# A change to a kernel

A Trainium2 kernel in raw Bass. Each change is traced through the code before it is run; then its result is given, and at the end why.

## The inputs

From the reference program:

~~~python
kernel_name = 'mk_gnn_preln_d1_gnn_r32_8821ce'
_drawn_inputs = setup_inputs
def setup_inputs(seed: int=0):
    np.random.seed(seed)
    _w = jnp.asarray
    def _rec_inputs():
        import jax
        import jax.numpy as jnp
        _gk = jax.random.key(seed)
        x = -0.000202 + 1 * jax.random.normal(jax.random.fold_in(_gk, 1), (50000, 128), jnp.float32)
        src = jax.random.randint(jax.random.fold_in(_gk, 2), (25000,), 0, 50000, jnp.int32)
        dst = jnp.minimum((50000 * jax.random.uniform(jax.random.fold_in(_gk, 3), (25000,)) ** 2.0).astype(jnp.int32), 49999)
        _o = jnp.argsort(dst, stable=True)
        src = src[_o]
        dst = dst[_o]
        edge_attr_32 = 0.000196303 + 1.00016 * jax.random.normal(jax.random.fold_in(_gk, 11), (25000, 32), jnp.float32)
        return (x, src, dst, edge_attr_32)
    x, src, dst, edge_attr_32 = _rec_inputs()
    def _L0_gnn_setup():
        import jax, jax.numpy as jnp
        import numpy as np
        N = 50000
        E = 25000
        NODE_DIM = 128
        EDGE_DIM = 32
        HIDDEN = 128
        def _linear_params(key, fan_in, fan_out):
            kw, kb = jax.random.split(key)
            bound = 1.0 / np.sqrt(fan_in)
            W = jax.random.uniform(kw, (fan_in, fan_out), minval=-bound, maxval=bound, dtype=jnp.float32)
            b = jax.random.uniform(kb, (fan_out,), minval=-bound, maxval=bound, dtype=jnp.float32)
            return (W, b)
        key = jax.random.key(seed)
        ks = jax.random.split(key, 7)
        h = jax.random.normal(ks[0], (N, NODE_DIM), dtype=jnp.float32)
        edge_index = jax.random.randint(ks[1], (2, E), 0, N, dtype=jnp.int64)
        edge_attr = jax.random.normal(ks[2], (E, EDGE_DIM), dtype=jnp.float32)
        Wm1, bm1 = _linear_params(ks[3], 2 * NODE_DIM + EDGE_DIM, HIDDEN)
        Wm2, bm2 = _linear_params(ks[4], HIDDEN, HIDDEN)
        Wu1, bu1 = _linear_params(ks[5], NODE_DIM + HIDDEN, HIDDEN)
        Wu2, bu2 = _linear_params(ks[6], HIDDEN, NODE_DIM)
        return {'h': h, 'edge_attr': edge_attr, 'Wm1': Wm1, 'bm1': bm1, 'Wm2': Wm2, 'bm2': bm2, 'Wu1': Wu1, 'bu1': bu1, 'Wu2': Wu2, 'bu2': bu2, 'edge_index': edge_index}
    _L0_gnn_all = _L0_gnn_setup()
    _L0_gnn_in = {k: v for k, v in _L0_gnn_all.items() if k in ('Wm1', 'bm1', 'Wm2', 'bm2', 'Wu1', 'bu1', 'Wu2', 'bu2')}
    del _L0_gnn_all
    return {'x': x, 'src': src, 'dst': dst, 'edge_attr_32': edge_attr_32, 'L0_gnn_Wm1': _L0_gnn_in['Wm1'], 'L0_gnn_bm1': _L0_gnn_in['bm1'], 'L0_gnn_Wm2': _L0_gnn_in['Wm2'], 'L0_gnn_bm2': _L0_gnn_in['bm2'], 'L0_gnn_Wu1': _L0_gnn_in['Wu1'], 'L0_gnn_bu1': _L0_gnn_in['bu1'], 'L0_gnn_Wu2': _L0_gnn_in['Wu2'], 'L0_gnn_bu2': _L0_gnn_in['bu2']}
def setup_inputs(seed=0):
    import zlib
    import numpy as np
    out = dict(_drawn_inputs(seed))
    spreads = {}
    factors = {'edge_attr_32': 8.0,
     'L0_gnn_Wm1': 6.792,
     'L0_gnn_bm1': 25.389,
     'L0_gnn_Wm2': 4.96,
     'L0_gnn_bm2': 33.164,
     'L0_gnn_bu1': 6.228,
     'L0_gnn_bu2': 4.107}
    for name, (base, spread) in spreads.items():
        noise = np.random.default_rng([zlib.crc32(name.encode()), seed]).standard_normal(out[name].shape)
        drawn = base * np.exp(spread * noise) if base else spread * noise
        out[name] = jnp.asarray(drawn.astype(out[name].dtype))
    for name, factor in factors.items():
        out[name] = (out[name] * factor).astype(out[name].dtype)
    return out
~~~

## The kernel

This version passes the check below. Parts that the changes do not touch are left out, as marked.

~~~python
from contextlib import ExitStack
import numpy as np
import concourse.bass as bass
from concourse import mybir
F32 = mybir.dt.float32
F32R = mybir.dt.float32r
I32 = mybir.dt.int32
ALU = mybir.AluOpType
ACT = mybir.ActivationFunctionType
AX_X = mybir.AxisListType.X
P = 128
N, E, D, DE = 50000, 25000, 128, 32
W = 4 * P
STEPS = -(-E // W)
ET = 4 * STEPS
SPARE = 3
GROUPS = -(-N // W)
LAST = N - W
NEW = (GROUPS - 1) * W
EPS = 1e-5
STAT = 10
TABLE = 18
AHEAD = 3
assert GROUPS == 2 * STEPS and (NEW - LAST) % 4 == 0
def run_steps(eng, total, first, last, unroll, body):
    first, last = -(-first // unroll) * unroll, last // unroll * unroll
    for s in range(first):
        body(s, s % unroll, s // unroll)
    with eng.Fori(first // unroll, last // unroll) as use:
        for slot in range(unroll):
            body(use * unroll + slot, slot, use)
    for s in range(last, total):
        body(s, s % unroll, s // unroll)
def at_least(s, k):
    return not isinstance(s, int) or s >= k
def below(s, k):
    return not isinstance(s, int) or s < k
def build(nc, x, ends, dst_rows, dst_cols, edge_t, wm1, bm1, wm2, bm2, wu1, bu1, wu2, bu2, out):
    with ExitStack() as ctx:
        def sb(name, shape, dt=F32, on=ctx):
            return on.enter_context(nc.sbuf_tensor(name, shape, dt))
        def ps(name, shape, dt=F32):
            return ctx.enter_context(nc.psum_tensor(name, shape, dt))
        def sem(name):
            return ctx.enter_context(nc.semaphore(name))
        hu_d = nc.dram_tensor("hu_scratch", (GROUPS, P, W), F32).ap()
        xh_d = nc.dram_tensor("xh_scratch", (GROUPS, P, W), F32).ap()
        ext_d = nc.dram_tensor("extremes_scratch", (2, ET), F32).ap()
        rng_d = nc.dram_tensor("ranges_scratch", (GROUPS, 2), I32).ap()
        w_src, w_dst, w_msg = sb("w_src", [P, D]), sb("w_dst", [P, D]), sb("w_msg", [P, D])
        w_edge = sb("w_edge", [DE, D])
        w_uh, w_ua, w_out = sb("w_uh", [P, D]), sb("w_ua", [P, D]), sb("w_out", [P, D])
        b_m1, b_m2, b_u1 = sb("b_m1", [P, 1]), sb("b_m2", [P, 1]), sb("b_u1", [P, 1])
        b_out = sb("b_out", [P, W])
        dst_f = sb("dst_f", [P, ET + SPARE])
        node = sb("node", [P, W])
        minus_base = sb("minus_base", [P, GROUPS])
        place, ones = sb("place", [P, 4]), sb("ones", [P, 1])
        ranges = sb("ranges", [1, GROUPS * 2], I32)
        msgs = sb("msgs", [P, ET + SPARE, D])
        hu_i, xh_i = sb("hu_i", [P, 4, W]), sb("xh_i", [P, 4, W])
        ht = sb("ht", [P, 2, 4, W])
        xh_o = sb("xh_o", [P, 2, 2, W])
        banks = [ps(f"bank{i}", [P, W]) for i in range(8)]
        s_w = sem("weights_loaded")
        s_idx = sem("indices_loaded")
        s_cst = sem("constants_made")
        s_pre = sem("table_steps")
        s_ext = sem("extremes_moved")
        s_rng = sem("ranges_moved")
        s_xn = [sem(f"nodes_loaded{i}") for i in range(4)]
        s_ed = [sem(f"edges_loaded{i}") for i in range(4)]
        s_xg = [sem(f"ends_gathered{i}") for i in range(4)]
        s_last = [sem(f"last_ends_gathered{t}") for t in range(8)]
        s_made = sem("gathers_issued")
        s_stat = sem("stat")
        s_sd = sem("sd_ready")
        s_zv = sem("z_by_vector")
        s_za = sem("z_by_scalar")
        s_xs, s_xh = sem("x_and_h_summed"), sem("xh_ready")
        s_tre, s_trn = sem("ends_transposed"), sem("nodes_transposed")
        s_hte, s_htn = sem("ht_of_ends_ready"), sem("ht_of_nodes_ready")
        s_hus, s_hu = sem("wh_summed"), sem("wh_ready")
        s_m1, s_m2, s_msg = sem("m1_summed"), sem("m2_summed"), sem("msg_summed")
        s_m1t, s_m2t, s_msgs = sem("m1t_ready"), sem("m2t_ready"), sem("msgs_ready")
        s_sto = [sem(f"scratch_stored{i}") for i in range(2)]
        s_ldh = [sem(f"hu_loaded{i}") for i in range(4)]
        s_ldx = [sem(f"xh_loaded{i}") for i in range(4)]
        s_hot, s_hot_x = sem("first_onehots_ready"), sem("more_onehots_ready")
        s_hot_a, s_hot_v = sem("last_onehots_by_scalar"), sem("last_onehots_by_vector")
        s_rel, s_dist, s_one = sem("places_in_group_ready"), sem("distances_ready"), sem("ones_made")
        s_hi, s_hi_x = sem("high_parts_ready"), sem("more_high_parts_ready")
        s_lo, s_lo_x = sem("low_parts_ready"), sem("more_low_parts_ready")
        s_used = [sem(f"further_tiles_used{i}") for i in range(2)]
        s_agg = sem("u_summed")
        s_pre_u = sem("pre_u_ready")
        s_ut = sem("u_ready")
        s_o = sem("out_summed")
        s_fin = sem("out_ready")
        s_out = [sem(f"out_stored{i}") for i in range(4)]
        def load_hu(sp, g, slot):
            sp.dma_start(hu_i[:, slot, :], hu_d[g]).then_inc(s_ldh[slot], 16)
        def load_xh(sp, g, slot):
            sp.dma_start(xh_i[:, slot, :], xh_d[g]).then_inc(s_ldx[slot], 16)
        with ExitStack() as one:
            xg = sb("xg", [P, 4, 8, D], on=one)
            xn = sb("xn", [P, 4, 8, D], on=one)
            zn = sb("zn", [P, 2, 8, D], on=one)
            edge = sb("edge", [DE, 4, W], on=one)
            ident = sb("ident", [P, P], on=one)
            ends_all = sb("ends_all", [P, STEPS, 8], I32, on=one)
            dst_i = sb("dst_i", [P, ET + SPARE], I32, on=one)
            minus_i = sb("minus_i", [P, GROUPS], I32, on=one)
            rows_i = sb("rows_i", [ET // 2, 2, P], I32, on=one)
            ext = sb("ext", [ET // 2, 2, 2], on=one)
            base_i = sb("base_i", [GROUPS, 1], I32, on=one)
            first, last = sb("first", [GROUPS, 1], on=one), sb("last", [GROUPS, 1], on=one)
            lo_f, hi_f = sb("lo_f", [GROUPS, 1], on=one), sb("hi_f", [GROUPS, 1], on=one)
            rng_i = sb("rng_i", [GROUPS, 2], I32, on=one)
# ... lines 120 to 136 left out
            def load_nodes(eng, s, slot):
                if below(s, STEPS - 1):
                    eng.dma_start(xn[:, slot].rearrange("p (h j) d -> p h (j d)", h=2),
                                  x[bass.ds(s * 2 * W, 2 * W), :].rearrange("(h p j) d -> p h (j d)", h=2, p=P)
                                  ).then_inc(s_xn[slot], 16)
                else:
                    for h, row in enumerate((s * 2 * W, LAST)):
                        eng.dma_start(xn[:, slot, 4 * h:4 * h + 4],
                                      x[row:row + W, :].rearrange("(p j) d -> p j d", p=P)).then_inc(s_xn[slot], 16)
            def load_edges(eng, s, slot):
                eng.dma_start(edge[:, slot], edge_t[:, bass.ds(s * W, W)]).then_inc(s_ed[slot], 16)
            def store_hu(eng, s, half):
                eng.wait_ge(s_htn, 2 * (s + 1))
                eng.wait_ge(s_hu, 2 * (s + 1))
                eng.dma_start(hu_d[bass.ds(2 * s, 2)].rearrange("g p f -> p g f"), ht[:, half, 2:4]
                              ).then_inc(s_sto[half], 16)
            def store_xh(eng, s, half):
                eng.wait_ge(s_xh, 2 * (s + 1))
                eng.dma_start(xh_d[bass.ds(2 * s, 2)].rearrange("g p f -> p g f"), xh_o[:, half]
                              ).then_inc(s_sto[half], 16)
            def sync_1(sp):
                sp.dma_start(ends_all[:], ends).then_inc(s_idx, 16)
                sp.dma_start(rows_i[:], dst_rows).then_inc(s_ext, 16)
                load_nodes(sp, 0, 0)
                sp.dma_start(dst_i[:], dst_cols).then_inc(s_ext, 16)
                sp.dma_start(b_m1[:], bm1).then_inc(s_w, 16)
                sp.dma_start(b_m2[:], bm2).then_inc(s_w, 16)
                sp.dma_start(b_u1[:], bu1).then_inc(s_w, 16)
                sp.wait_ge(s_pre, 3)
                for a in range(2):
                    sp.dma_start(ext_d[a].rearrange("(q k) -> q k", k=2), ext[:, a, :]).then_inc(s_ext, 16)
                load_nodes(sp, 1, 1)
                load_edges(sp, 0, 0)
                sp.wait_ge(s_ext, 64)
                for a in range(2):
                    sp.dma_start(ext_all[:, a, :], ext_d[a].partition_broadcast(P)).then_inc(s_ext, 16)
                for to, of in ((w_src, wm1[0:D]), (w_dst, wm1[D:2 * D]), (w_edge, wm1[2 * D:2 * D + DE]), (w_msg, wm2),
                               (w_ua, wu1[D:2 * D])):
                    sp.dma_start(to[:], of).then_inc(s_w, 16)
                load_edges(sp, 1, 1)
                load_nodes(sp, 2, 2)
                load_edges(sp, 2, 2)
                load_nodes(sp, 3, 3)
                load_edges(sp, 3, 3)
                for to, of in ((w_uh, wu1[0:D]), (w_out, wu2), (b_out, bu2)):
                    sp.dma_start(to[:], of).then_inc(s_w, 16)
                sp.wait_ge(s_pre, TABLE)
                sp.dma_start(rng_d, rng_i[:]).then_inc(s_rng, 16)
                sp.wait_ge(s_rng, 16)
                sp.dma_start(ranges[:], rng_d.rearrange("(o g) c -> o (g c)", o=1)).then_inc(s_rng, 16)
                for half in range(2):
                    sp.wait_ge(s_sto[half], 32)
                for t in range(8):
                    sp.wait_ge(s_last[t], 16)
                for g in range(4):
                    load_hu(sp, g, g)
                    load_xh(sp, g, g)
                store_hu(sp, STEPS - 1, (STEPS - 1) % 2)
                store_xh(sp, STEPS - 1, (STEPS - 1) % 2)
            def gpsimd_1(pool):
                pool.iota(base_i[:], [[0, 1]], base=0, channel_multiplier=W).then_inc(s_cst, 1)
                pool.iota(up_i, [[1, ET]], base=1, channel_multiplier=0).then_inc(s_cst, 1)
                pool.iota(down_i, [[-1, ET]], base=ET, channel_multiplier=0).then_inc(s_cst, 1)
                pool.iota(node_i, [[1, 4], [4, P]], base=0, channel_multiplier=0).then_inc(s_cst, 1)
                pool.iota(minus_i[:], [[-W, GROUPS]], base=0, channel_multiplier=0).then_inc(s_cst, 1)
                pool.memset(ident[:], 0.0).then_inc(s_cst, 1)
                pool.memset(msgs[:, ET:, :], 0.0).then_inc(s_cst, 1)
                pool.memset(eps[:], EPS).then_inc(s_cst, 1)
                pool.wait_ge(s_idx, 16)
                for s in range(STEPS):
                    slot, use = s % 4, s // 4
                    if s >= 4:
                        pool.wait_ge(s_tre, 2 * (s - 3))
                    for t in range(8):
                        n = 8 * s + t
                        if n >= AHEAD:
                            pool.wait_ge(s_made, n - AHEAD + 1)
                        pool.indirect_dma_start(
                            xg[:, slot, t, :], None, x,
                            bass.IndirectOffsetOnAxis(ap=ends_all[:, s, t:t + 1], axis=0), engine_sem=s_made
                            ).then_inc(s_xg[slot] if s < STEPS - 1 else s_last[t], 16)
                    if s == 0:
                        pool.wait_ge(s_cst, 6)
                        pool.affine_select(out=ident[:], in_=ident[:], compare_op=ALU.not_equal, fill=1.0, base=0,
                                           pattern=[[-1, P]], channel_multiplier=1).then_inc(s_cst, 1)
# ... lines 222 to 248 left out
            def vector_1(dve):
                steps = [0]
                def did(ins, wait=True):
                    steps[0] += 1
                    ins.then_inc(s_pre, 1)
                    if wait:
                        dve.wait_ge(s_pre, steps[0])
                start_table(dve, did)
                def stat_of_nodes(s, slot, t):
                    return dve.bn_stats(bn[:, slot % 2, 8 + t, :], xn[:, slot, t, :])
                def stat_of_ends(s, slot, use):
                    if below(s, STEPS - 1):
                        dve.wait_ge(s_xg[slot], 128 * use + 128)
                    for t in range(8):
                        if not below(s, STEPS - 1):
                            dve.wait_ge(s_last[t], 16)
                        ins = dve.bn_stats(bn[:, (slot + 1) % 2, t, :], xg[:, slot, t, :])
                    ins.then_inc(s_stat, 1)
                def statistics(s, slot, between):
                    half = slot % 2
# ... lines 269 to 272 left out
                    dve.wait_ge(s_stat, STAT * s + 1)
                    dve.tensor_tensor(pair[:, of], bn[:, half, of, 1:3], bn[:, half, of, 4:6], ALU.add).then_inc(s_stat, 1)
                    dve.tensor_tensor(diff[:, of], bn[:, half, of, 1], bn[:, half, of, 4], ALU.subtract
                                      ).then_inc(s_stat, 1)
# ... lines 277 to 282 left out
                    dve.scalar_tensor_tensor(out=var[:, of], in0=pair[:, of, 1], scalar=1.0 / D, in1=sq[:, of], op0=ALU.mult,
                                             op1=ALU.add).then_inc(s_stat, 1)
                    for i in range(2, 6):
                        between(i)
# ... lines 287 to 306 left out
                def x_plus_h(s, slot, h):
                    half = slot % 2
                    dve.tensor_tensor(xh_o[:, half, h, :].rearrange("p (j d) -> p j d", j=4),
                                      zn[:, half, 4 * h:4 * h + 4, :], xn[:, slot, 4 * h:4 * h + 4, :], ALU.add
                                      ).then_inc(s_xs, 1)
                def add_b_out(s, slot, h):
                    dve.wait_ge(s_xs, 2 * s + h + 1)
                    dve.tensor_tensor(xh_o[:, slot % 2, h, :], xh_o[:, slot % 2, h, :], b_out[:], ALU.add
                                      ).then_inc(s_xh, 1)
                def normalise(s, slot):
                    dve.wait_ge(s_stat, STAT * (s + 2))
                    half = (slot + 1) % 2
                    for t in range(8):
                        ins = dve.tensor_scalar(xg[:, slot, t, :], xg[:, slot, t, :], rstd[:, half, t:t + 1],
                                                shift[:, half, t:t + 1], ALU.mult, ALU.add)
                        if t % 4 == 3:
                            ins.then_inc(s_zv, 1)
                def body(s, slot, use):
                    prev, after = (slot - 1) % 4, (slot + 1) % 4
                    if not at_least(s, 1):
                        dve.wait_ge(s_xn[0], 16)
                        for t in range(8):
                            ins = stat_of_nodes(0, 0, t)
                        ins.then_inc(s_stat, 1)
                        finish_table(dve, did)
                        assert steps[0] == TABLE
                    if below(s, STEPS - 1):
                        dve.wait_ge(s_xn[after], 16 * (use + (slot == 3)) + (16 if below(s, STEPS - 2) else 32))
                    def between(i):
                        if i < 8 and below(s, STEPS - 1):
                            stat_of_nodes(s + 1, after, i)
                        if i == 8 and at_least(s, 1):
                            dve.wait_ge(s_za, 2 * s)
                            if at_least(s, 3):
                                dve.wait_ge(s_sto[prev % 2], 64 * use + 32 * ((slot - 1) // 2))
                        if i in (8, 9) and at_least(s, 1):
                            x_plus_h(s - 1, prev, i - 8)
                        if i >= 10 and at_least(s, 1):
                            if not at_least(s, 2):
                                dve.wait_ge(s_w, 16 * 11)
                            add_b_out(s - 1, prev, i - 10)
                    def nothing(i):
                        pass
                    statistics(s, slot, between if below(s, STEPS) else nothing)
                    if at_least(s, 1):
                        normalise(s - 1, prev)
                    if not below(s, STEPS):
                        for i in range(8, 12):
                            between(i)
                    if below(s, STEPS):
                        stat_of_ends(s, slot, use)
                run_steps(dve, STEPS + 1, 4, STEPS - 2, 4, body)
            def scalar_1(act):
                act.wait_ge(s_w, 16 * 11)
                act.wait_ge(s_cst, 8)
                def body(s, slot, use):
                    has_nodes, has_ends = below(s, STEPS), at_least(s, 1) and below(s, STEPS + 1)
                    has_msg = at_least(s, 2)
                    prev = (slot - 1) % 4
                    def normalise(tiles):
                        for t in tiles:
                            ins = act.activation(zn[:, slot % 2, t - 8, :], xn[:, slot, t - 8, :], ACT.Relu,
                                                 bias=shift[:, slot % 2, t:t + 1], scale=rstd[:, slot % 2, t:t + 1])
                        ins.then_inc(s_za, 1)
                    def relu_ends():
                        for q in range(2):
                            act.wait_ge(s_tre, 2 * (s - 1) + q + 1)
                            act.activation(ht[:, prev % 2, q, :], p_tr[q][:], ACT.Relu).then_inc(s_hte, 1)
                    def relu_nodes():
                        for q in range(2):
                            act.wait_ge(s_trn, 2 * s + q + 1)
                            act.activation(ht[:, slot % 2, 2 + q, :], p_tr[2 + q][:], ACT.Relu).then_inc(s_htn, 1)
                    def w_h(s, half, n):
                        act.wait_ge(s_hus, 2 * s + n + 1)
                        act.activation(ht[:, half, 2 + n, :], p_hu[:], ACT.Identity, bias=b_u1[:]).then_inc(s_hu, 1)
                    def m1t_of():
                        act.wait_ge(s_m1, s - 1)
                        act.activation(m1t[:], p_m1[:], ACT.Relu, bias=b_m1[:]).then_inc(s_m1t, 1)
                    def m2t_of():
                        act.wait_ge(s_m2, s - 1)
                        act.activation(m2t[:], p_m2[:], ACT.Relu, bias=b_m2[:]).then_inc(s_m2t, 1)
                    def msgs_of():
                        act.wait_ge(s_msg, s - 1)
                        act.activation(msgs[:, bass.ds(4 * (s - 2), 4), :], p_msg[:].rearrange("p (j d) -> p j d", j=4),
                                       ACT.Copy).then_inc(s_msgs, 1)
# ... lines 392 to 394 left out
                    if at_least(s, 3) and below(s, STEPS - 1):
                        act.wait_ge(s_m1, s - 2)
                        load_edges(act, s + 1, (slot + 1) % 4)
                    if at_least(s, 2) and below(s, STEPS + 1):
                        if not below(s, STEPS):
                            w_h(s - 2, slot % 2, 1)
                    if below(s, STEPS + 1):
                        of = slice(0 if at_least(s, 1) else 8, 16 if has_nodes else 8)
                        act.wait_ge(s_stat, STAT * s + 5)
                        act.activation(sd[:, of], var[:, of], ACT.Sqrt, bias=eps[:]).then_inc(s_sd, 1)
                    if at_least(s, 2) and has_nodes:
                        w_h(s - 2, slot % 2, 1)
# ... lines 407 to 434 left out
            def tensor_1(pe):
                pe.wait_ge(s_w, 16 * 11)
                pe.wait_ge(s_cst, 9)
                def transposes_of_ends(s, slot):
                    for q in range(2):
                        pe.wait_ge(s_zv, 2 * s + q + 1)
                        if at_least(s, 1):
                            pe.wait_ge(s_hte, 2 * (s - 1) + q + 1)
                        for j in range(4):
                            ins = pe.transpose(p_tr[q][:, j * P:(j + 1) * P], xg[:, slot, 4 * q + j, :], ident[:])
                        ins.then_inc(s_tre, 1)
                def transposes_of_nodes(s, slot):
                    for q in range(2):
                        pe.wait_ge(s_za, 2 * s + q + 1)
                        if at_least(s, 1):
                            pe.wait_ge(s_htn, 2 * (s - 1) + q + 1)
                        for j in range(4):
                            ins = pe.transpose(p_tr[2 + q][:, j * P:(j + 1) * P], zn[:, slot % 2, 4 * q + j, :], ident[:])
                        ins.then_inc(s_trn, 1)
                def w_h(s, slot, n):
                    pe.wait_ge(s_htn, 2 * s + 1 + n)
                    if n or at_least(s, 1):
                        pe.wait_ge(s_hu, 2 * s + n)
                    pe.matmul(p_hu[:], w_uh[:], ht[:, slot % 2, 2 + n, :], start=True, stop=True).then_inc(s_hus, 1)
                def m1_of(s, slot, use):
                    pe.wait_ge(s_ed[slot], 16 * use + 16)
                    if at_least(s, 1):
                        pe.wait_ge(s_m1t, s)
                    pe.matmul(p_m1[:], w_edge[:], edge[:, slot, :], start=True, stop=False)
                    pe.wait_ge(s_hte, 2 * s + 1)
                    pe.matmul(p_m1[:], w_src[:], ht[:, slot % 2, 0, :], start=False, stop=False)
                    pe.wait_ge(s_hte, 2 * s + 2)
                    pe.matmul(p_m1[:], w_dst[:], ht[:, slot % 2, 1, :], start=False, stop=True).then_inc(s_m1, 1)
                def m2_of(s):
                    pe.wait_ge(s_m1t, s + 1)
                    pe.matmul(p_m2[:], w_msg[:], m1t[:], start=True, stop=True).then_inc(s_m2, 1)
                def msg_of(s):
                    pe.wait_ge(s_m2t, s + 1)
                    if at_least(s, 1):
                        pe.wait_ge(s_msgs, s)
                    for j in range(4):
                        ins = pe.matmul(p_msg[:, j * D:(j + 1) * D], m2t[:, j * P:(j + 1) * P], w_ua[:],
                                        start=True, stop=True)
                    ins.then_inc(s_msg, 1)
                def body(s, slot, use):
                    prev, prev2 = (slot - 1) % 4, (slot - 2) % 4
                    has_msg, has_ends = at_least(s, 2), at_least(s, 1) and below(s, STEPS + 1)
                    if has_msg:
                        m1_of(s - 2, prev2, use - (slot < 2))
                    if has_ends:
                        w_h(s - 1, prev, 0)
                    if has_msg:
                        m2_of(s - 2)
                    if has_ends:
                        w_h(s - 1, prev, 1)
                    if has_ends and below(s, STEPS):
                        transposes_of_ends(s - 1, prev)
                    if has_msg:
                        msg_of(s - 2)
                    if has_ends and not below(s, STEPS):
                        transposes_of_ends(s - 1, prev)
                    if below(s, STEPS):
                        transposes_of_nodes(s, slot)
                run_steps(pe, STEPS + 2, 4, STEPS - 1, 4, body)
        with ExitStack() as two:
            hot = sb("hot", [P, 16, W], F32R, on=two)
            high, low = sb("high", [P, 16, D], F32R, on=two), sb("low", [P, 16, D], F32R, on=two)
            u_t = sb("u_t", [P, 2, W], on=two)
            dist = sb("dist", [P, W], on=two)
            out_o = xh_o[:].rearrange("p a b w -> p (a b) w")
            p_agg, p_out = banks[0:4], banks[4:8]
            def sync_2(sp):
                for half in range(2):
                    sp.wait_ge(s_sto[half], 32 * ((STEPS + 1 - half) // 2))
                def store(g, slot):
                    sp.wait_ge(s_fin, g + 1)
                    if below(g, GROUPS - 1):
                        rows, of = out[bass.ds(g * W, W), :], out_o[:, slot, :]
                    else:
                        rows, of = out[NEW:N, :], out_o[(NEW - LAST) // 4:P, slot, :]
                    sp.dma_start(rows.rearrange("(p j) d -> p (j d)", j=4), of).then_inc(s_out[slot], 16)
                def body(g, slot, use):
                    if at_least(g, 3) and below(g, GROUPS - 1):
                        sp.wait_ge(s_ut, g - 2)
                        load_hu(sp, g + 1, (slot + 1) % 4)
                    if below(g, GROUPS) and at_least(g, 4):
                        sp.wait_ge(s_fin, g - 3)
                        load_xh(sp, g, slot)
                    if at_least(g, 4):
                        store(g - 4, slot)
                run_steps(sp, GROUPS + 4, 4, GROUPS, 4, body)
                for slot in range(4):
                    sp.wait_ge(s_out[slot], 16 * len(range(slot, GROUPS, 4)))
            class EdgeTiles:
                def __init__(self, eng, name):
                    self.eng = eng
                    self.regs = [eng.alloc_register(f"{name}_range{i}") for i in range(8)]
                    self.count = eng.alloc_register(f"{name}_count")
                    eng.reg_mov(self.count, 0)
                    self.in_pair = [eng.alloc_register(f"{name}_in_pair{i}") for i in range(2)]
                    for count in self.in_pair:
                        eng.reg_mov(count, 1)
                def up_to(self):
                    self.eng.reg_add(self.count, self.count, 1)
                    return self.eng.snap(self.count, min_val=1, max_val=GROUPS * ET)
                def wait_for_slot(self, pair):
                    count = self.in_pair[pair]
                    self.eng.wait_ge(s_used[pair], self.eng.snap(count, min_val=1, max_val=GROUPS * ET))
                    self.eng.reg_add(count, count, 1)
                def visit(self, g, slot, regular, more, before=None):
                    eng = self.eng
                    if slot == 0:
                        n = 8 if below(g, GROUPS - 3) else 2 * (GROUPS - g)
                        eng.load(self.regs[0:n], ranges[0:1, bass.ds(g * 2, n)])
                    lo = eng.snap(self.regs[2 * slot], min_val=0, max_val=ET - 2)
                    hi = eng.snap(self.regs[2 * slot + 1], min_val=2, max_val=ET)
                    if before is not None:
                        before(lo + 1)
                    regular(lo, 2 * slot, 0)
                    with eng.If(hi > lo + 2):
                        more(lo + 2, 8 + slot, None)
                        with eng.If(hi > lo + 3):
                            with eng.Fori(lo + 3, hi, 4) as k:
                                more(k, 12, 0)
                                more(k + 1, 13, 0)
                                with eng.If(hi > k + 2):
                                    more(k + 2, 14, 1)
                                    more(k + 3, 15, 1)
                    regular(lo + 1, 2 * slot + 1, 1)
            def gpsimd_2(pool):
                pool.wait_ge(s_pre, TABLE)
                pool.wait_ge(s_rng, 32)
                tiles = EdgeTiles(pool, "pool")
                def body(g, slot, use):
                    def part(k, at):
                        return pool.tensor_tensor(low[:, at, :], msgs[:, k, :], high[:, at, :].bitcast(F32), ALU.subtract)
                    def regular(k, at, n):
                        pool.wait_ge(s_hi, 2 * g + n + 1)
                        part(k, at).then_inc(s_lo, 1)
                    def more(k, at, pair):
                        pool.wait_ge(s_hi_x, tiles.up_to())
                        part(k, at).then_inc(s_lo_x, 1)
                    def place_of(k):
                        if slot < 3:
                            if at_least(g, 4):
                                pool.wait_ge(s_dist, 3 * use + slot - 2)
                            pool.tensor_tensor(place[:, slot:slot + 1], dst_f[:, bass.ds(k, 1)],
                                               minus_base[:, bass.ds(g, 1)], ALU.add).then_inc(s_rel, 1)
                    if not at_least(g, 1):
                        pool.memset(ones[:], 1.0).then_inc(s_one, 1)
                    tiles.visit(g, slot, regular, more, place_of)
                run_steps(pool, GROUPS, 4, GROUPS, 4, body)
            def vector_2(dve):
                dve.wait_ge(s_tre, 2 * STEPS)
                dve.wait_ge(s_rng, 32)
                tiles = EdgeTiles(dve, "dve")
                def onehots(g, slot):
                    def onehot(k, at):
                        return dve.tensor_scalar(hot[:, at, :], node[:], dst_f[:, bass.ds(k, 1)],
                                                 minus_base[:, bass.ds(g, 1)], ALU.subtract, ALU.is_equal)
                    def regular(k, at, n):
                        if n == 0:
                            onehot(k, at).then_inc(s_hot, 1)
                        elif slot == 3:
                            onehot(k, at).then_inc(s_hot_v, 1)
                    def more(k, at, pair):
                        if pair is not None:
                            tiles.wait_for_slot(pair)
                        tiles.up_to()
                        onehot(k, at).then_inc(s_hot_x, 1)
                    if at_least(g, 4):
                        dve.wait_ge(s_agg, g - 3)
                    tiles.visit(g, slot, regular, more)
                def add_w_h(g, slot, use):
                    dve.wait_ge(s_agg, g + 1)
                    dve.wait_ge(s_ldh[slot], 16 * use + 16)
                    dve.tensor_tensor(hu_i[:, slot, :], p_agg[slot][:], hu_i[:, slot, :], ALU.add).then_inc(s_pre_u, 1)
                def finish(g, slot, use):
                    dve.wait_ge(s_o, g + 1)
                    dve.wait_ge(s_ldx[slot], 16 * use + 16)
                    if at_least(g, 4):
                        dve.wait_ge(s_out[slot], 16 * use)
                    elif not at_least(g, 1):
                        for half in range(2):
                            dve.wait_ge(s_sto[half], 32 * ((STEPS + 1 - half) // 2))
                    dve.tensor_tensor(out_o[:, slot, :], p_out[slot][:], xh_i[:, slot, :], ALU.add).then_inc(s_fin, 1)
                def body(g, slot, use):
                    if below(g, GROUPS):
                        onehots(g, slot)
                    if at_least(g, 2) and below(g, GROUPS + 2):
                        add_w_h(g - 2, (slot - 2) % 4, use - (slot < 2))
                    if at_least(g, 4):
                        finish(g - 4, slot, use - 1)
                run_steps(dve, GROUPS + 4, 8, GROUPS, 4, body)
            def scalar_2(act):
                act.wait_ge(s_trn, 2 * STEPS)
                act.wait_ge(s_xs, 2 * STEPS)
                act.wait_ge(s_rng, 32)
                act.wait_ge(s_msgs, STEPS)
                tiles = EdgeTiles(act, "act")
                def high_parts(g, slot, use):
                    def part(k, at):
                        return act.activation(high[:, at, :], msgs[:, k, :], ACT.Copy)
                    def regular(k, at, n):
                        count = 3 * use + slot + 1
                        if n == 1 and slot < 3:
                            act.wait_ge(s_rel, count)
                            if at_least(g, 1):
                                act.wait_ge(s_hot_a, count - 1)
                            act.activation(dist[:], node[:], ACT.Abs, bias=place[:, slot:slot + 1], scale=-1.0
                                           ).then_inc(s_dist, 1)
                        part(k, at).then_inc(s_hi, 1)
                        if n == 1 and slot < 3:
                            act.wait_ge(s_dist, count)
                            if not at_least(g, 1):
                                act.wait_ge(s_one, 1)
                            act.activation(hot[:, at, :], dist[:], ACT.Relu, bias=ones[:], scale=-1.0
                                           ).then_inc(s_hot_a, 1)
                    def more(k, at, pair):
                        if pair is not None:
                            tiles.wait_for_slot(pair)
                        tiles.up_to()
                        part(k, at).then_inc(s_hi_x, 1)
                    if at_least(g, 4):
                        act.wait_ge(s_agg, g - 3)
                    tiles.visit(g, slot, regular, more)
                def u_of(g, slot):
                    act.wait_ge(s_pre_u, g + 1)
                    if at_least(g, 2):
                        act.wait_ge(s_o, g - 1)
                    act.activation(u_t[:, slot % 2, :], hu_i[:, slot, :], ACT.Relu).then_inc(s_ut, 1)
                def body(g, slot, use):
                    if below(g, GROUPS):
                        high_parts(g, slot, use)
                    if at_least(g, 2):
                        u_of(g - 2, (slot - 2) % 4)
                run_steps(act, GROUPS + 2, 4, GROUPS, 4, body)
            def tensor_2(pe):
                pe.wait_ge(s_rng, 32)
                tiles = EdgeTiles(pe, "pe")
                for pair in range(2):
                    pe.matmul(p_out[0][:, 0:D], w_out[:], w_out[:], start=True, stop=True).then_inc(s_used[pair], 2)
                def sums(g, slot, use):
                    to = p_agg[slot][:]
                    def add(at, stop, start=False):
                        pe.matmul(to, low[:, at, :], hot[:, at, :], start=start, stop=False, skip_group_check=True)
                        return pe.matmul(to, high[:, at, :], hot[:, at, :], start=False, stop=stop,
                                         skip_group_check=True)
                    def regular(k, at, n):
                        if n == 0:
                            pe.wait_ge(s_hot, g + 1)
                        elif slot < 3:
                            pe.wait_ge(s_hot_a, 3 * use + slot + 1)
                        else:
                            pe.wait_ge(s_hot_v, use + 1)
                        pe.wait_ge(s_lo, 2 * g + n + 1)
                        ins = add(at, n == 1, n == 0)
                        if n == 1:
                            ins.then_inc(s_agg, 1)
                    def more(k, at, pair):
                        count = tiles.up_to()
                        pe.wait_ge(s_hot_x, count)
                        pe.wait_ge(s_lo_x, count)
                        ins = add(at, False)
                        if pair is not None:
                            ins.then_inc(s_used[pair], 1)
                    if at_least(g, 4):
                        pe.wait_ge(s_pre_u, g - 3)
                    tiles.visit(g, slot, regular, more)
                def outs(g, slot):
                    to = p_out[slot]
                    if at_least(g, 4):
                        pe.wait_ge(s_fin, g - 3)
                    pe.wait_ge(s_ut, g + 1)
                    for j in range(4):
                        ins = pe.matmul(to[:, j * D:(j + 1) * D], u_t[:, slot % 2, j * P:(j + 1) * P],
                                        w_out[:], start=True, stop=True)
                    ins.then_inc(s_o, 1)
                def body(g, slot, use):
                    if at_least(g, 3):
                        outs(g - 3, (slot - 3) % 4)
                    if below(g, GROUPS):
                        sums(g, slot, use)
                run_steps(pe, GROUPS + 3, 8, GROUPS, 4, body)
            def both(first, second):
                def program(eng):
                    first(eng)
                    second(eng)
                return program
            with nc.Block() as block:
                block.sync(both(sync_1, sync_2))
# ... lines 726 to 729 left out
def kernel(**inputs):
# ... lines 731 to 739 left out
    def get(name):
        return np.asarray(inputs["L0_gnn_" + name])
# ... lines 742 to 749 left out
    args = [nc.dram_tensor(k, v.shape, mybir.dt.from_np(v.dtype), kind="ExternalInput").ap() for k, v in arrays.items()]
    out = nc.dram_tensor("out", (N, D), F32, kind="ExternalOutput").ap()
# ... lines 752 to 754 left out
~~~

## The check

Each version is built for the chip and then run in the instruction-level simulator with its race detector on. The run must end, and the outputs must be finite and agree with the reference within bounds. A version can fail by a data race, a semaphore race, a deadlock, NaN or inf, wrong values, a read of memory that it has not written, or a refusal by the build. The simulator fills memory that was never written with NaN and refuses most reads of bytes that still belong to an earlier tile.

## Change 1, to the kernel above

~~~diff
--- before.py
+++ after.py
@@ -43,8 +43,7 @@
             return ctx.enter_context(nc.psum_tensor(name, shape, dt))
         def sem(name):
             return ctx.enter_context(nc.semaphore(name))
-        hu_d = nc.dram_tensor("hu_scratch", (GROUPS, P, W), F32).ap()
-        xh_d = nc.dram_tensor("xh_scratch", (GROUPS, P, W), F32).ap()
+        hx_d = nc.dram_tensor("hx_scratch", (GROUPS, P, 2, W), F32).ap()
         ext_d = nc.dram_tensor("extremes_scratch", (2, ET), F32).ap()
         rng_d = nc.dram_tensor("ranges_scratch", (GROUPS, 2), I32).ap()
         w_src, w_dst, w_msg = sb("w_src", [P, D]), sb("w_dst", [P, D]), sb("w_msg", [P, D])
@@ -58,7 +57,7 @@
         place, ones = sb("place", [P, 4]), sb("ones", [P, 1])
         ranges = sb("ranges", [1, GROUPS * 2], I32)
         msgs = sb("msgs", [P, ET + SPARE, D])
-        hu_i, xh_i = sb("hu_i", [P, 4, W]), sb("xh_i", [P, 4, W])
+        hx_i = sb("hx_i", [P, 4, 2, W])
         ht = sb("ht", [P, 2, 4, W])
         xh_o = sb("xh_o", [P, 2, 2, W])
         banks = [ps(f"bank{i}", [P, W]) for i in range(8)]
@@ -84,8 +83,7 @@
         s_m1, s_m2, s_msg = sem("m1_summed"), sem("m2_summed"), sem("msg_summed")
         s_m1t, s_m2t, s_msgs = sem("m1t_ready"), sem("m2t_ready"), sem("msgs_ready")
         s_sto = [sem(f"scratch_stored{i}") for i in range(2)]
-        s_ldh = [sem(f"hu_loaded{i}") for i in range(4)]
-        s_ldx = [sem(f"xh_loaded{i}") for i in range(4)]
+        s_ld = [sem(f"hx_loaded{i}") for i in range(8)]
         s_hot, s_hot_x = sem("first_onehots_ready"), sem("more_onehots_ready")
         s_hot_a, s_hot_v = sem("last_onehots_by_scalar"), sem("last_onehots_by_vector")
         s_rel, s_dist, s_one = sem("places_in_group_ready"), sem("distances_ready"), sem("ones_made")
@@ -98,10 +96,12 @@
         s_o = sem("out_summed")
         s_fin = sem("out_ready")
         s_out = [sem(f"out_stored{i}") for i in range(4)]
-        def load_hu(sp, g, slot):
-            sp.dma_start(hu_i[:, slot, :], hu_d[g]).then_inc(s_ldh[slot], 16)
-        def load_xh(sp, g, slot):
-            sp.dma_start(xh_i[:, slot, :], xh_d[g]).then_inc(s_ldx[slot], 16)
+        def hx(slot, k):
+            at = hx_i if slot < 4 else ht.rearrange("p a (s k) w -> p (a s) k w", k=2)
+            return at[:, slot % 4, k, :]
+        def load(sp, g, slot):
+            at = hx_i if slot < 4 else ht.rearrange("p a (s k) w -> p (a s) k w", k=2)
+            sp.dma_start(at[:, slot % 4], hx_d[g]).then_inc(s_ld[slot], 16)
         with ExitStack() as one:
             xg = sb("xg", [P, 4, 8, D], on=one)
             xn = sb("xn", [P, 4, 8, D], on=one)
@@ -148,11 +148,11 @@
             def store_hu(eng, s, half):
                 eng.wait_ge(s_htn, 2 * (s + 1))
                 eng.wait_ge(s_hu, 2 * (s + 1))
-                eng.dma_start(hu_d[bass.ds(2 * s, 2)].rearrange("g p f -> p g f"), ht[:, half, 2:4]
+                eng.dma_start(hx_d[bass.ds(2 * s, 2), :, 0, :].rearrange("g p f -> p g f"), ht[:, half, 2:4]
                               ).then_inc(s_sto[half], 16)
             def store_xh(eng, s, half):
                 eng.wait_ge(s_xh, 2 * (s + 1))
-                eng.dma_start(xh_d[bass.ds(2 * s, 2)].rearrange("g p f -> p g f"), xh_o[:, half]
+                eng.dma_start(hx_d[bass.ds(2 * s, 2), :, 1, :].rearrange("g p f -> p g f"), xh_o[:, half]
                               ).then_inc(s_sto[half], 16)
             def sync_1(sp):
                 sp.dma_start(ends_all[:], ends).then_inc(s_idx, 16)
@@ -189,8 +189,7 @@
                 for t in range(8):
                     sp.wait_ge(s_last[t], 16)
                 for g in range(4):
-                    load_hu(sp, g, g)
-                    load_xh(sp, g, g)
+                    load(sp, g, g)
                 store_hu(sp, STEPS - 1, (STEPS - 1) % 2)
                 store_xh(sp, STEPS - 1, (STEPS - 1) % 2)
             def gpsimd_1(pool):
@@ -499,8 +498,7 @@
         with ExitStack() as two:
             hot = sb("hot", [P, 16, W], F32R, on=two)
             high, low = sb("high", [P, 16, D], F32R, on=two), sb("low", [P, 16, D], F32R, on=two)
-            u_t = sb("u_t", [P, 2, W], on=two)
-            dist = sb("dist", [P, W], on=two)
+            u_t = sb("u_t", [P, 4, W], on=two)
             out_o = xh_o[:].rearrange("p a b w -> p (a b) w")
             p_agg, p_out = banks[0:4], banks[4:8]
             def sync_2(sp):
@@ -513,16 +511,15 @@
                     else:
                         rows, of = out[NEW:N, :], out_o[(NEW - LAST) // 4:P, slot, :]
                     sp.dma_start(rows.rearrange("(p j) d -> p (j d)", j=4), of).then_inc(s_out[slot], 16)
+                for g in range(4, 8):
+                    load(sp, g, g)
                 def body(g, slot, use):
-                    if at_least(g, 3) and below(g, GROUPS - 1):
-                        sp.wait_ge(s_ut, g - 2)
-                        load_hu(sp, g + 1, (slot + 1) % 4)
-                    if below(g, GROUPS) and at_least(g, 4):
+                    if at_least(g, 4) and below(g, GROUPS - 4):
                         sp.wait_ge(s_fin, g - 3)
-                        load_xh(sp, g, slot)
+                        load(sp, g + 4, (slot + 4) % 8)
                     if at_least(g, 4):
-                        store(g - 4, slot)
-                run_steps(sp, GROUPS + 4, 4, GROUPS, 4, body)
+                        store(g - 4, slot % 4)
+                run_steps(sp, GROUPS + 4, 8, GROUPS - 8, 8, body)
                 for slot in range(4):
                     sp.wait_ge(s_out[slot], 16 * len(range(slot, GROUPS, 4)))
             class EdgeTiles:
@@ -607,25 +604,26 @@
                     tiles.visit(g, slot, regular, more)
                 def add_w_h(g, slot, use):
                     dve.wait_ge(s_agg, g + 1)
-                    dve.wait_ge(s_ldh[slot], 16 * use + 16)
-                    dve.tensor_tensor(hu_i[:, slot, :], p_agg[slot][:], hu_i[:, slot, :], ALU.add).then_inc(s_pre_u, 1)
+                    dve.wait_ge(s_ld[slot], 16 * use + 16)
+                    if at_least(g, 4):
+                        dve.wait_ge(s_o, g - 3)
+                    dve.tensor_tensor(u_t[:, slot % 4, :], p_agg[slot % 4][:], hx(slot, 0), ALU.add).then_inc(s_pre_u, 1)
                 def finish(g, slot, use):
                     dve.wait_ge(s_o, g + 1)
-                    dve.wait_ge(s_ldx[slot], 16 * use + 16)
                     if at_least(g, 4):
-                        dve.wait_ge(s_out[slot], 16 * use)
+                        dve.wait_ge(s_out[slot % 4], 32 * use + 16 * (slot // 4))
                     elif not at_least(g, 1):
                         for half in range(2):
                             dve.wait_ge(s_sto[half], 32 * ((STEPS + 1 - half) // 2))
-                    dve.tensor_tensor(out_o[:, slot, :], p_out[slot][:], xh_i[:, slot, :], ALU.add).then_inc(s_fin, 1)
+                    dve.tensor_tensor(out_o[:, slot % 4, :], p_out[slot % 4][:], hx(slot, 1), ALU.add).then_inc(s_fin, 1)
                 def body(g, slot, use):
                     if below(g, GROUPS):
-                        onehots(g, slot)
+                        onehots(g, slot % 4)
                     if at_least(g, 2) and below(g, GROUPS + 2):
-                        add_w_h(g - 2, (slot - 2) % 4, use - (slot < 2))
+                        add_w_h(g - 2, (slot - 2) % 8, use - (slot < 2))
                     if at_least(g, 4):
-                        finish(g - 4, slot, use - 1)
-                run_steps(dve, GROUPS + 4, 8, GROUPS, 4, body)
+                        finish(g - 4, (slot - 4) % 8, use - (slot < 4))
+                run_steps(dve, GROUPS + 4, 8, GROUPS, 8, body)
             def scalar_2(act):
                 act.wait_ge(s_trn, 2 * STEPS)
                 act.wait_ge(s_xs, 2 * STEPS)
@@ -639,16 +637,14 @@
                         count = 3 * use + slot + 1
                         if n == 1 and slot < 3:
                             act.wait_ge(s_rel, count)
-                            if at_least(g, 1):
-                                act.wait_ge(s_hot_a, count - 1)
-                            act.activation(dist[:], node[:], ACT.Abs, bias=place[:, slot:slot + 1], scale=-1.0
-                                           ).then_inc(s_dist, 1)
+                            act.activation(hot[:, at, :], node[:], ACT.Abs, bias=place[:, slot:slot + 1],
+                                           scale=-1.0).then_inc(s_dist, 1)
                         part(k, at).then_inc(s_hi, 1)
                         if n == 1 and slot < 3:
                             act.wait_ge(s_dist, count)
                             if not at_least(g, 1):
                                 act.wait_ge(s_one, 1)
-                            act.activation(hot[:, at, :], dist[:], ACT.Relu, bias=ones[:], scale=-1.0
+                            act.activation(hot[:, at, :], hot[:, at, :].bitcast(F32), ACT.Relu, bias=ones[:], scale=-1.0
                                            ).then_inc(s_hot_a, 1)
                     def more(k, at, pair):
                         if pair is not None:
@@ -660,9 +656,7 @@
                     tiles.visit(g, slot, regular, more)
                 def u_of(g, slot):
                     act.wait_ge(s_pre_u, g + 1)
-                    if at_least(g, 2):
-                        act.wait_ge(s_o, g - 1)
-                    act.activation(u_t[:, slot % 2, :], hu_i[:, slot, :], ACT.Relu).then_inc(s_ut, 1)
+                    act.activation(u_t[:, slot, :], u_t[:, slot, :], ACT.Relu).then_inc(s_ut, 1)
                 def body(g, slot, use):
                     if below(g, GROUPS):
                         high_parts(g, slot, use)
@@ -707,7 +701,7 @@
                         pe.wait_ge(s_fin, g - 3)
                     pe.wait_ge(s_ut, g + 1)
                     for j in range(4):
-                        ins = pe.matmul(to[:, j * D:(j + 1) * D], u_t[:, slot % 2, j * P:(j + 1) * P],
+                        ins = pe.matmul(to[:, j * D:(j + 1) * D], u_t[:, slot, j * P:(j + 1) * P],
                                         w_out[:], start=True, stop=True)
                     ins.then_inc(s_o, 1)
                 def body(g, slot, use):
~~~

### Trace

1. The diff, in order.
 - `hu_d`, `xh_d` become `hx_d` (GROUPS, P, 2, W). `hu_i`, `xh_i` become `hx_i` [P,4,2,W].
 - `s_ldh`, `s_ldx` (4+4) become `s_ld` (8).
 - `hx` and `load` map slots 0..3 to `hx_i` and slots 4..7 to a view of `ht`.
 - `store_hu` and `store_xh` write planes 0 and 1 of `hx_d`. `sync_1` loads groups 0..3.
 - `u_t` grows to 4 slots and `dist` goes.
 - `sync_2` loads groups 4..7 up front, then g+4, with unroll 8.
 - `vector_2` writes `u_t`, waits on `s_o`, and uses 8 slots.
 - `scalar_2` puts Abs into `hot` and runs Relu in place on `hot` and `u_t`.
 - `tensor_2` reads `u_t[:, slot]`.

2. Constants: STEPS = 49, ET = 196, GROUPS = 98, LAST = 49488, NEW = 49664.

3. Space. Persistent bytes per partition: seven weights 3584, three biases 12, `b_out` 2048, `dst_f` 796, `node` 2048, `minus_base` 392, `place` and `ones` 20, `ranges` 784, `msgs` 101888, `hx_i` 16384, `ht` 16384, `xh_o` 8192; sum 152532. The second phase holds `hot` 32768, `high` and `low` 16384, `u_t` 8192; sum 57344. The total in that phase is 209876 against about 212,800 usable, so under 3,000 bytes remain there.

4. View of `ht`. "p a (s k) w -> p (a s) k w" with k=2 has steps a = 4W, s = 2W, so (a s) merges with step 2W. Slot 4 is `ht[:,0,0:2]`, slot 5 `ht[:,0,2:4]`, slot 6 `ht[:,1,0:2]`, slot 7 `ht[:,1,2:4]`. The partition stays dim 0, so the operands are legal.

5. DRAM layout. Each half-step store writes plane 0 or 1 of groups 2s and 2s+1. A load of `hx_d[g]` is [P,2,W], matching its destination. Groups 0..3 need steps 0 and 1, and `s_sto[half] >= 32` stands before their loads. Groups 4 and up are loaded after `s_sto` reaches 32*25 = 800 and 32*24 = 768, which is every store. DRAM reads are covered.

6. Load reuse in `sync_2`. The loop covers g = 8..87. At g=4, `s_fin >= 1` precedes loading group 8 into slot 0; finish(0) is DVE's last read of group 0. At g=40, `s_fin >= 37` precedes group 44 into slot 4, last held by group 36. At g=93, group 97 goes to slot 1 after `s_fin >= 90`, finish(89). All indices match.

7. DVE counts. For g=2 the wait is `s_ld[0] >= 16`. For g=8, slot 0, use 1, add_w_h(6) has slot 6, use 0: 16. For body g=50, group 48 has slot 0, use 6: 112, the seventh load. Group 97 has slot 1, use 12: 208, the thirteenth. `s_out` for group 37 (slot 5, use 4) is 128+16 = 144, nine earlier stores. `finish` drops its load wait, but add_w_h of the same group already waited on the same DMA, which carries both planes.

8. `u_t` reuse. DVE writes group g's slot after `s_o >= g-3`, meaning outs(g-4) has read that slot; for group 10 that is `s_o >= 7`. ACT's in-place Relu waits `s_pre_u`, and PE waits `s_ut`. A cycle? outs(6) comes in PE body 9 and needs `s_fin >= 3`, finish(2) in DVE body 6, earlier than body 12, where add_w_h(10) stands. No cycle. The enlarged `u_t` covers first-phase bytes, some under hidden names; its first write follows `s_agg >= 1`, which needs PE, ACT, Pool and DVE all in the second phase.

9. Abs into `hot[:, at]`. For g at least 4, ACT waited `s_agg >= g-3`, so the earlier reader of that slot is done. Relu waits `s_dist`. Rounding to F32R leaves zero at 0 and distances of one or more at one or more, so Relu(1-d) still gives the one-hot. At g=0 the write lands on first-phase bytes after `s_msgs >= 49`, by which point PE has transposed and summed everything.

10. Slots 4..7: are all users of `ht` finished before the first `load(sp, 4, 4)`? The last waits before it on the sync queue are `s_last`, `s_htn >= 98`, `s_hu >= 98`, `s_xh >= 98` for issuing the last stores, then `s_sto` at 800 and 768. These cover `ht[:, half, 2:4]`, which stores and w_h read: slots 5 and 7 close.

11. The ends' quarters are read by `pe.matmul(p_m1[:], w_src[:], ht[:, slot % 2, 0, :], ...)` and its `w_dst` twin. For slot 6, the last reader is m1_of(47), in PE body 49 before w_h(48, 0). MATMULs complete in program order, as the Trainium skill says of TensorE, so `s_hu` at 98, which needs w_h(48, 1), comes after it. Slot 6 closes.

12. For slot 4, the last reader is m1_of(48), slot 0, in PE body 50. PE body 49 runs m1_of(47), w_h(48,0), m2_of(47), w_h(48,1), msg_of(47), transposes_of_ends(48). So m1_of(48) is issued after both w_h sums that feed `s_hus` = 98. ACT's `relu_ends` for step 48 also writes `ht[:, 0, 0:2]` after transposes_of_ends(48), which again follows w_h(48,1) on PE. The sync chain names neither `s_hte` 98 nor `s_m1` 49.

13. Indirect order? `s_xh` = 98 comes from DVE body 49: normalise(48), then x_plus_h and add_b_out, which wait `s_za` and `s_xs`, never `s_m1` or `s_m2`. `s_htn` = 98 comes from node transposes in body 48. Only the place of ACT's w_h(48, 1) could help: it would have to follow m1t_of(48), whose `s_m1 >= 49` wait exists only in ACT body 50. That call is not printed: the visible calls stop at `below(s, STEPS + 1)` and cover step 47. No printed wait of the producer requires such an order, and PE has w_h(48,1) ready a body earlier.

14. Consequence: the DMA of group 4 into `ht[:,0,0:2]` has no printed order with ACT's write and PE's read of step 48's transposed ends. Previously `hu_i` and `xh_i` were private, so the `s_sto` waits sufficed. A collision would also damage either step 48's messages or group 4's data, but the unordered pair is found first.

15. Weighing. Space, slot arithmetic, `u_t` and `hot` hold. The one open fault is the missing order between the last ends' use of `ht` and the load into slot 4. The unseen position of ACT's final w_h is the residual doubt. The forecast is a data race on SBUF in `ht`.

Verdict before the run: it fails with a data race (chance of passing: 22 in 100).

### Result

The version failed with a data race.

~~~text
RaceCondition: Single-core race (core 0)
WRITE(ht) without proper synchronization with prior op READ(ht) which is PE instruction #1268, but this WRITE is only synchronized with PE instructions through #1254. The current op is SDMA packets on HWDGE queue of SP (qSPDynamicHW) engines 0,1,2,3,4,5,6,7,8,9,10,11,12,13,14,15 (#34 on engine 0).
Prior Instruction I-8364 :  PE Matmult wait:S[ht_of_ends_ready]>=97 out=[dt.float32@bank4_set:[[512, 128], [1, 512]]] in=[dt.float32@ht_set:[[4096, 128], [1, 512]], dt.float32@w_src_set:[[128, 128], [1, 128]]] start_tensor_calc=False stop_tensor_calc=False tile_size=(128, 128) tile_position=(0, 0) 
Current Instruction I-105 :  SP DMACopy wait:S[scratch_stored1]>=768 out=[dt.float32@ht_set:[[4096, 128], [1, 1024]]] in=[dt.float32@hx_scratch_set+524288:[[1024, 128], [1, 1024]]] queue=qSPDynamicHW mode=Copy oob_is_err=True cce_op=AluOpType.bypass single_packet=False ant_dge_precooked=True  update:S[hx_loaded4]+=16
~~~

## Trying a fix

Step 12 found this fault. The prior READ waits `ht_of_ends_ready` >= 97 = 2 * 48 + 1, so it is the `w_src` matmul of `m1_of(48)`, PE #1268; the WRITE is `load(sp, 4, 4)`, updating `hx_loaded4`, ordered only through PE #1254. The repair must supply `s_m1 >= STEPS`.

~~~diff
--- before.py
+++ after.py
@@ -512,4 +512,5 @@
                         rows, of = out[NEW:N, :], out_o[(NEW - LAST) // 4:P, slot, :]
                     sp.dma_start(rows.rearrange("(p j) d -> p (j d)", j=4), of).then_inc(s_out[slot], 16)
+                sp.wait_ge(s_m1, STEPS)
                 for g in range(4, 8):
                     load(sp, g, g)
~~~

The 49th increment of `s_m1` sits on the `w_dst` matmul of `m1_of(48)`, after the `w_src` one; PE had waited `s_hte` at 97 and 98, so ACT's writes are ordered too. The other quarters rest on `s_hu` and `s_sto`. No deadlock is in sight: nothing that step 48 needs waits on this queue position. No bytes are added. A hidden fault in the enlarged `u_t` or the in-place `hot` is the remaining risk. Chance of passing: 89 in 100.

The patched version passed the check.

The run confirms that the race between the load into slot 4 and the read of the ends is gone and that no other fault shows; the patched version was not run on a chip. The added `sp.wait_ge(s_m1, STEPS)` cures the fault. It orders more than the fault requires: groups 5 to 7, whose parts of `ht` `m1_of(48)` does not read, and all that follows on the sync queue now wait for `m1_of(48)` too. No other printed place needs mending.

## Why change 1 failed

The rule is that a wait protects only what is ordered before the increments it counts. The `s_sto` waits cover scratch stores, whose SBUF sources are `ht[:, half, 2:4]` and `xh_o`, not the ends in `ht[:, 0, 0:2]`. Before the change, `hu_i` and `xh_i` were buffers of their own.

A chip could be harmed (not run). The Trainium skill's overview says that engines order themselves only by semaphores. The DMA could overwrite the ends before PE reads them, or ACT could overwrite group 4's data.

The trace in hindsight. The forecast was right. Step 12 decided it, by placing `m1_of(48)` after both `w_h(48, n)`, and step 14 named the pair that the message reports. The recount agrees: 800 and 768 for `s_sto`, and 209876 bytes in the second phase.

Step 13 rested on left-out lines of `scalar_1`: the call that makes `s_hu` reach 98 for step 48 is not printed. The result settles that doubt, since the load was not ordered after the read. The further pair of step 14, ACT's write against the load, is not in the message; the added wait orders it as well. The patched version keeps the new layout and the `u_t` and `hot` edits, so the simulator accepts those too.

To carry over. When a prefetch is moved into a buffer from an earlier phase, list the last reader and writer of each part of that buffer, and check that the waits before the DMA order it after each one, directly or through the order of other engines. Waits on stores from one part do not by themselves cover matmuls that read another part.
